# A change to a kernel

A Trainium2 kernel in Tile for eight cores. Each change is traced through the code before it is run; then its result is given, and at the end why.

## The inputs

From the reference program:

~~~python
kernel_name = 'mk_xattn_ffn_d1_seqx_r8_a5a2f4'
~~~

The reference program's inputs, by name, type and shape, before any split over the cores:

~~~text
x: bfloat16 [4, 256, 256]
ctx_512: bfloat16 [4, 512, 64]
L0_xattn_Wq: bfloat16 [256, 256]
L0_xattn_Wkv_expand: bfloat16 [512, 64]
L0_xattn_Wout: bfloat16 [256, 256]
L0_ffn_gate_w: bfloat16 [16, 256]
L0_ffn_w_gate: bfloat16 [16, 256, 176]
L0_ffn_w_up: bfloat16 [16, 256, 176]
L0_ffn_w_down: bfloat16 [16, 176, 256]
L0_ffn_sw_gate: bfloat16 [256, 352]
L0_ffn_sw_up: bfloat16 [256, 352]
L0_ffn_sw_down: bfloat16 [352, 256]
~~~

## The kernel

This version passes the check below.

~~~python
import numpy as np
import ml_dtypes
import concourse.bass as bass
import concourse.tile as tile
from concourse import mybir
F32 = mybir.dt.float32
BF = mybir.dt.bfloat16
ALU = mybir.AluOpType
ACT = mybir.ActivationFunctionType
AX = mybir.AxisListType
NEG = -1.0e30
def input_shard_spec():
    b = (("core_a", "core_b"), None, None)
    return {"x": b, "ctx_512": b}
def _consts():
    bf = ml_dtypes.bfloat16
    ident = np.eye(128, dtype=np.float32)
    mask = np.zeros((2, 128, 256), np.float32)
    i = np.arange(128)[:, None]
    k = np.arange(256)[None, :]
    for h in range(2):
        mask[h] = np.where(k <= 2 * i + h, 0.0, NEG)
    amat = np.zeros((8, 128, 8, 128), np.float32)
    ip = np.arange(128)[:, None]
    it = np.arange(128)[None, :]
    for c in range(8):
        b, h = c // 2, c % 2
        for r in range(8):
            rb, rh = r // 2, r % 2
            if rb < b:
                amat[c, :, r, :] = 1.0
            elif rb == b:
                amat[c, :, r, :] = (2 * ip + rh < 2 * it + h)
    ex = np.zeros((16, 2816), np.float32)
    for e in range(16):
        ex[e, e * 176:(e + 1) * 176] = 1.0
    return ident.astype(bf), mask.astype(bf), amat.reshape(8, 128, 1024).astype(bf), ex.astype(bf)
def kernel(tc, ins, outs):
    nc = tc.nc
    x, ctx = ins["x"], ins["ctx_512"]
    wq, wkv, wo = ins["L0_xattn_Wq"], ins["L0_xattn_Wkv_expand"], ins["L0_xattn_Wout"]
    gw, wg, wu, wd = ins["L0_ffn_gate_w"], ins["L0_ffn_w_gate"], ins["L0_ffn_w_up"], ins["L0_ffn_w_down"]
    sg, su, sd = ins["L0_ffn_sw_gate"], ins["L0_ffn_sw_up"], ins["L0_ffn_sw_down"]
    out = outs[0]
    c_id, c_mask, c_a, c_ex = _consts()
    d_id = nc.inline_tensor(c_id, name="cident")
    d_mask = nc.inline_tensor(c_mask, name="cmask")
    d_a = nc.inline_tensor(c_a, name="camat")
    d_ex = nc.inline_tensor(c_ex, name="cexp")
    from contextlib import ExitStack
    with ExitStack() as es:
        cp = es.enter_context(tc.sbuf_pool(name="cst", bufs=1))
        wp = es.enter_context(tc.sbuf_pool(name="work", bufs=1))
        lp = es.enter_context(tc.sbuf_pool(name="loop", bufs=3))
        psA = es.enter_context(tc.psum_pool(name="psA", bufs=2))
        psB = es.enter_context(tc.psum_pool(name="psB", bufs=2))
        psC = es.enter_context(tc.psum_pool(name="psC", bufs=1))
        pid = nc.sync.partition_id()
        xs = cp.tile([128, 256], BF, name="xs")
        nc.sync.dma_start(out=xs[:], in_=x[0].rearrange("(i two) c -> i two c", two=2)[:, bass.ds(pid % 2, 1), :].rearrange("i o c -> i (o c)"))
        ident = cp.tile([128, 128], BF, name="ident")
        nc.scalar.dma_start(out=ident[:], in_=d_id[:, :])
        wq_s = cp.tile([128, 2, 256], BF, name="wq_s")
        nc.scalar.dma_start(out=wq_s[:], in_=wq.rearrange("(t p) c -> p t c", p=128))
        ctx_s = cp.tile([128, 2, 64], BF, name="ctx_s")
        nc.scalar.dma_start(out=ctx_s[:], in_=ctx[0, 0:256, :].rearrange("(t p) c -> p t c", p=128))
        wkv_s = cp.tile([128, 4, 64], BF, name="wkv_s")
        nc.scalar.dma_start(out=wkv_s[:], in_=wkv.rearrange("(t p) c -> p t c", p=128))
        mask = cp.tile([128, 256], BF, name="mask")
        nc.sync.dma_start(out=mask[:], in_=d_mask.rearrange("a p c -> p a c")[:, bass.ds(pid % 2, 1), :].rearrange("p o c -> p (o c)"))
        wo_s = cp.tile([128, 2, 256], BF, name="wo_s")
        nc.scalar.dma_start(out=wo_s[:], in_=wo.rearrange("(t p) c -> p t c", p=128))
        gw_s = cp.tile([16, 256], BF, name="gw_s")
        nc.scalar.dma_start(out=gw_s[:], in_=gw[:, :])
        amat = cp.tile([128, 8, 128], BF, name="amat")
        nc.sync.dma_start(out=amat[:].rearrange("p a b -> p (a b)"), in_=d_a.rearrange("a p c -> p a c")[:, bass.ds(pid, 1), :].rearrange("p o c -> p (o c)"))
        ex = cp.tile([16, 2816], BF, name="ex")
        nc.sync.dma_start(out=ex[:], in_=d_ex[:, :])
        NI = 3168
        wg_s = cp.tile([128, 2, NI], BF, name="wg_s")
        wu_s = cp.tile([128, 2, NI], BF, name="wu_s")
        wd_s = cp.tile([128, 25, 256], BF, name="wd_s")
        for t in range(2):
            nc.sync.dma_start(out=wg_s[:, t, 2816:], in_=sg[t * 128:(t + 1) * 128, :])
            nc.sync.dma_start(out=wu_s[:, t, 2816:], in_=su[t * 128:(t + 1) * 128, :])
        for t in range(2):
            nc.sync.dma_start(out=wg_s[:, t, 0:2816].rearrange("p (e i) -> p e i", e=16), in_=wg[:, t * 128:(t + 1) * 128, :].rearrange("e p i -> p e i"))
            nc.sync.dma_start(out=wu_s[:, t, 0:2816].rearrange("p (e i) -> p e i", e=16), in_=wu[:, t * 128:(t + 1) * 128, :].rearrange("e p i -> p e i"))
        nc.sync.dma_start(out=wd_s[:, 0:22, :], in_=wd.rearrange("e i c -> (e i) c").rearrange("(j p) c -> p j c", p=128))
        nc.sync.dma_start(out=wd_s[:, 22:24, :], in_=sd[0:256, :].rearrange("(j p) c -> p j c", p=128))
        nc.sync.dma_start(out=wd_s[0:96, 24, :], in_=sd[256:352, :])
        eps = cp.tile([128, 1], F32, name="eps")
        nc.vector.memset(eps[:], -0.5)
        def transp(dst, src, npart_in, nfree_in):
            p = psB.tile([128, 256], BF, name="tp")
            nc.tensor.transpose(p[0:nfree_in, 0:npart_in], src, ident[0:npart_in, 0:npart_in])
            nc.vector.tensor_copy(dst, p[0:nfree_in, 0:npart_in] if dst.shape[-1] == npart_in else p[0:nfree_in, 0:npart_in])
        wqT = cp.tile([128, 2, 16, 32], BF, name="wqT")
        nc.vector.memset(wqT[:].rearrange("p a b c -> p (a b c)"), 0.0)
        for ot in range(2):
            for kt in range(2):
                p = psB.tile([128, 128], BF, name="tp")
                nc.tensor.transpose(p[:], wq_s[:, ot, kt * 128:(kt + 1) * 128], ident[:])
                nc.vector.tensor_copy(wqT[:, kt, ot * 8:(ot + 1) * 8, 0:16], p[:].rearrange("p (a b) -> p a b", a=8))
        wkT = cp.tile([64, 16, 32], BF, name="wkT")
        wvT = cp.tile([64, 256], BF, name="wvT")
        nc.vector.memset(wkT[:].rearrange("p b c -> p (b c)"), 0.0)
        for ot in range(4):
            p = psB.tile([128, 128], BF, name="tp")
            nc.tensor.transpose(p[0:64, :], wkv_s[:, ot, :], ident[:])
            if ot < 2:
                nc.vector.tensor_copy(wkT[:, ot * 8:(ot + 1) * 8, 0:16], p[0:64, :].rearrange("p (a b) -> p a b", a=8))
            else:
                nc.vector.tensor_copy(wvT[:, (ot - 2) * 128:(ot - 1) * 128], p[0:64, :])
        ctxT = cp.tile([64, 256], BF, name="ctxT")
        for t in range(2):
            p = psB.tile([128, 128], BF, name="tp")
            nc.tensor.transpose(p[0:64, :], ctx_s[:, t, :], ident[:])
            nc.vector.tensor_copy(ctxT[:, t * 128:(t + 1) * 128], p[0:64, :])
        woT = cp.tile([128, 2, 256], BF, name="woT")
        for ot in range(2):
            for kt in range(2):
                p = psB.tile([128, 128], BF, name="tp")
                nc.tensor.transpose(p[:], wo_s[:, ot, kt * 128:(kt + 1) * 128], ident[:])
                nc.vector.tensor_copy(woT[:, kt, ot * 128:(ot + 1) * 128], p[:])
        gwT = cp.tile([128, 2, 16], BF, name="gwT")
        for kt in range(2):
            p = psB.tile([128, 128], BF, name="tp")
            nc.tensor.transpose(p[:, 0:16], gw_s[:, kt * 128:(kt + 1) * 128], ident[0:16, 0:16])
            nc.vector.tensor_copy(gwT[:, kt, :], p[:, 0:16])
        def rstd_of(src, nm):
            st = wp.tile([128, 6], F32, name=nm + "st")
            nc.vector.bn_stats(st[:], src)
            mv = wp.tile([128, 2], F32, name=nm + "mv")
            nc.vector.bn_aggr(mv[:], st[:])
            ve = wp.tile([128, 1], F32, name=nm + "ve")
            nc.vector.tensor_scalar(ve[:], mv[:, 1:2], 1e-5, None, ALU.add)
            rs = wp.tile([128, 1], F32, name=nm + "rs")
            nc.gpsimd.tensor_tensor(rs[:], ve[:], eps[:], ALU.pow)
            return mv, rs
        mv1, rs1 = rstd_of(xs[:], "l1")
        hl = wp.tile([128, 256], BF, name="hl")
        nc.vector.tensor_scalar(hl[:], xs[:], mv1[:, 0:1], rs1[:], ALU.subtract, ALU.mult)
        hlT = wp.tile([128, 2, 128], BF, name="hlT")
        for kt in range(2):
            p = psB.tile([128, 128], BF, name="tp")
            nc.tensor.transpose(p[:], hl[:, kt * 128:(kt + 1) * 128], ident[:])
            nc.vector.tensor_copy(hlT[:, kt, :], p[:])
        qT = wp.tile([128, 4, 128], BF, name="qT")
        kT = wp.tile([128, 4, 256], BF, name="kT")
        v = wp.tile([128, 2, 256], BF, name="v")
        for t in range(4):
            p = psA.tile([128, 256], F32, name="mm")
            nc.tensor.matmul(p[:], wkT[:, 4 * t:4 * t + 4, :].rearrange("p a b -> p (a b)"), ctxT[:], start=True, stop=True)
            nc.vector.tensor_copy(kT[:, t, :], p[:])
        for t in range(2):
            p = psA.tile([128, 256], F32, name="mm")
            nc.tensor.matmul(p[:], ctxT[:, t * 128:(t + 1) * 128], wvT[:], start=True, stop=True)
            nc.vector.tensor_copy(v[:, t, :], p[:])
        for t in range(4):
            p = psA.tile([128, 256], F32, name="mm")
            for kt in range(2):
                nc.tensor.matmul(p[:, 0:128], wqT[:, kt, 4 * t:4 * t + 4, :].rearrange("p a b -> p (a b)"), hlT[:, kt, :], start=(kt == 0), stop=(kt == 1))
            nc.vector.tensor_scalar(qT[:, t, :], p[:, 0:128], 0.25, None, ALU.mult)
        ops = psC.tile([128, 256], F32, name="ops")
        nm = wp.tile([128, 16], F32, name="nm")
        sm = wp.tile([128, 16], F32, name="sm")
        for h in range(16):
            t, j = h // 4, h % 4
            r = slice(32 * j, 32 * j + 16)
            p = psA.tile([128, 256], F32, name="mm")
            nc.tensor.matmul(p[:], ident[:], mask[:], start=True, stop=False)
            nc.tensor.matmul(p[:], qT[r, t, :], kT[r, t, :], start=False, stop=True)
            nc.vector.tensor_reduce(nm[:, h:h + 1], p[:], AX.X, ALU.max, negate=True)
            pe = lp.tile([128, 256], BF, name="pe")
            nc.scalar.activation(pe[:], p[:], ACT.Exp, bias=nm[:, h:h + 1], accum_out=sm[:, h:h + 1])
            tp = psB.tile([128, 2, 128], BF, name="tp2")
            for kb in range(2):
                nc.tensor.transpose(tp[:, kb, :], pe[:, kb * 128:(kb + 1) * 128], ident[:])
            pT = lp.tile([128, 2, 128], BF, name="pT")
            nc.vector.tensor_copy(pT[:], tp[:])
            for kb in range(2):
                nc.tensor.matmul(ops[:, 16 * h:16 * h + 16], pT[:, kb, :], v[:, kb, 16 * h:16 * h + 16], start=(kb == 0), stop=(kb == 1))
        ri = wp.tile([128, 16], F32, name="ri")
        nc.vector.reciprocal(ri[:], sm[:])
        at = wp.tile([128, 16, 16], BF, name="at")
        nc.vector.tensor_tensor(at[:], ops[:].rearrange("p (a b) -> p a b", a=16), ri[:].unsqueeze(2).broadcast_to([128, 16, 16]), ALU.mult)
        atT = wp.tile([128, 2, 128], BF, name="atT")
        atf = at[:].rearrange("p a b -> p (a b)")
        for kt in range(2):
            p = psB.tile([128, 128], BF, name="tp")
            nc.tensor.transpose(p[:], atf[:, kt * 128:(kt + 1) * 128], ident[:])
            nc.vector.tensor_copy(atT[:, kt, :], p[:])
        p = psA.tile([128, 256], F32, name="mm")
        for kt in range(2):
            nc.tensor.matmul(p[:], atT[:, kt, :], woT[:, kt, :], start=(kt == 0), stop=(kt == 1))
        x2 = wp.tile([128, 256], F32, name="x2")
        nc.vector.tensor_tensor(x2[:], xs[:], p[:], ALU.add)
        mv2, rs2 = rstd_of(x2[:], "l2")
        h32 = wp.tile([128, 256], F32, name="h32")
        nc.vector.tensor_scalar(h32[:], x2[:], mv2[:, 0:1], rs2[:], ALU.subtract, ALU.mult)
        hh = wp.tile([128, 2, 256], BF, name="hh")
        nc.vector.tensor_copy(hh[:, 0, :], h32[:])
        nc.vector.tensor_tensor(hh[:, 1, :], h32[:], hh[:, 0, :], ALU.subtract)
        hT = wp.tile([128, 2, 2, 128], BF, name="hT")
        for s in range(2):
            for kt in range(2):
                p = psB.tile([128, 128], BF, name="tp")
                nc.tensor.transpose(p[:], hh[:, s, kt * 128:(kt + 1) * 128], ident[:])
                nc.vector.tensor_copy(hT[:, s, kt, :], p[:])
        lg = psA.tile([128, 256], F32, name="mm")
        n = 0
        for s in range(2):
            for kt in range(2):
                nc.tensor.matmul(lg[:, 0:16], hT[:, s, kt, :], gwT[:, kt, :], start=(n == 0), stop=(n == 3))
                n += 1
        ls = wp.tile([128, 16], F32, name="ls")
        nc.vector.tensor_copy(ls[:], lg[:, 0:16])
        m8 = wp.tile([128, 8], F32, name="m8")
        nc.vector.max(m8[:], ls[:])
        nmx = wp.tile([128, 1], F32, name="nmx")
        nc.vector.tensor_scalar(nmx[:], m8[:, 0:1], -1.0, None, ALU.mult)
        e16 = wp.tile([128, 16], F32, name="e16")
        z = wp.tile([128, 1], F32, name="z")
        nc.scalar.activation(e16[:], ls[:], ACT.Exp, bias=nmx[:], accum_out=z[:])
        nc.vector.tensor_copy(m8[:, 4:8], m8[:, 0:4])
        rp = wp.tile([128, 16], F32, name="rp")
        nc.vector.memset(m8[:, 4:8], 3.0e38)
        nc.vector.match_replace(rp[:], m8[:], ls[:], 3.2e38)
        mk = wp.tile([128, 16], BF, name="mk")
        nc.vector.tensor_scalar(mk[:], rp[:], 3.1e38, None, ALU.is_ge)
        em = wp.tile([128, 16], F32, name="em")
        s4 = wp.tile([128, 1], F32, name="s4")
        nc.vector.scalar_tensor_tensor(em[:], e16[:], 1.0, mk[:], ALU.mult, ALU.mult, accum_out=s4[:])
        dn = wp.tile([128, 1], F32, name="dn")
        nc.vector.scalar_tensor_tensor(dn[:], z[:], 1e-20, s4[:], ALU.mult, ALU.add)
        rd = wp.tile([128, 1], F32, name="rd")
        nc.vector.reciprocal(rd[:], dn[:])
        mall = wp.tile([128, 8, 16], BF, name="mall")
        with tc.collective(replica_groups=[list(range(8))], shared_outs=[mall[:]], sems=1) as cc:
            (recv,) = cc.sems
            inc = cc.remote_dma_broadcast_einops(mall[:], mk[:], remote_sem=recv, repeat="R p f -> S p R f")
            cc.wait_inc(recv, inc, acquire=[mall[:]])
        rk = psA.tile([128, 256], F32, name="mm")
        for r in range(8):
            nc.tensor.matmul(rk[:, 0:16], amat[:, r, :], mall[:, r, :], start=(r == 0), stop=(r == 7))
        kp = wp.tile([128, 16], F32, name="kp")
        nc.vector.scalar_tensor_tensor(kp[:], rk[:, 0:16], 127.5, em[:], ALU.is_lt, ALU.mult)
        wt = wp.tile([128, 16], BF, name="wt")
        nc.vector.tensor_scalar(wt[:], kp[:], rd[:], None, ALU.mult)
        wT = wp.tile([16, 128], BF, name="wT")
        p = psB.tile([128, 128], BF, name="tp")
        nc.tensor.transpose(p[0:16, :], wt[:], ident[:])
        nc.vector.tensor_copy(wT[:], p[0:16, :])
        yps = psC.tile([128, 256], F32, name="yps")
        tiles = [22, 23, 24] + list(range(22))
        for n, jt in enumerate(tiles):
            np_ = 96 if jt == 24 else 128
            g = psA.tile([128, 256], F32, name="mm")
            for kt in range(2):
                nc.tensor.matmul(g[0:np_, 0:128], wg_s[:, kt, jt * 128:jt * 128 + np_], hT[:, 0, kt, :], start=(kt == 0), stop=(kt == 1))
            for kt in range(2):
                nc.tensor.matmul(g[0:np_, 128:256], wu_s[:, kt, jt * 128:jt * 128 + np_], hT[:, 0, kt, :], start=(kt == 0), stop=(kt == 1))
            s_ = lp.tile([128, 128], BF, name="sil")
            nc.scalar.activation(s_[0:np_, :], g[0:np_, 0:128], ACT.Silu)
            t_ = lp.tile([128, 128], BF, name="tmid")
            nc.vector.tensor_tensor(t_[0:np_, :], s_[0:np_, :], g[0:np_, 128:256], ALU.mult)
            if jt < 22:
                wx = psB.tile([128, 128], F32, name="tp2")
                nc.tensor.matmul(wx[:], ex[:, jt * 128:(jt + 1) * 128], wT[:], start=True, stop=True)
                m_ = lp.tile([128, 128], BF, name="mid")
                nc.vector.tensor_tensor(m_[:], t_[:], wx[:], ALU.mult)
            else:
                m_ = t_
            nc.tensor.matmul(yps[:], m_[0:np_, :], wd_s[0:np_, jt, :], start=(n == 0), stop=(n == 24))
        yo = wp.tile([128, 256], BF, name="yo")
        nc.vector.tensor_tensor(yo[:], yps[:], x2[:], ALU.add)
        yall = wp.tile([128, 8, 256], BF, name="yall")
        with tc.collective(replica_groups=[list(range(8))], shared_outs=[yall[:]], sems=1) as cc:
            (recv,) = cc.sems
            inc = cc.remote_dma_broadcast_einops(yall[:], yo[:], remote_sem=recv, repeat="R p f -> S p R f")
            cc.wait_inc(recv, inc, acquire=[yall[:]])
        nc.sync.dma_start(out=out.rearrange("b (i h) c -> i b h c", h=2), in_=yall[:].rearrange("i (b h) c -> i b h c", h=2))
~~~

## The check

Each version is built for the chip and then run in the instruction-level simulator with its race detector on. The run must end, and the outputs must be finite and agree with the reference within bounds. A version can fail by a data race, a semaphore race, a deadlock, NaN or inf, wrong values, a read of memory that it has not written, or a refusal by the build. The simulator fills memory that was never written with NaN and refuses most reads of bytes that still belong to an earlier tile. Tile gives a tile its slot at its first write; tiles of one tag take their slots in the order in which the code first writes them, while other ready work may be reordered; a deadlock over slots is found when the kernel is built.

## Change 1, to the kernel above

~~~diff
--- before.py
+++ after.py
@@ -1,40 +1,38 @@
+from contextlib import ExitStack
+import ml_dtypes
 import numpy as np
-import ml_dtypes
 import concourse.bass as bass
-import concourse.tile as tile
 from concourse import mybir
 F32 = mybir.dt.float32
 BF = mybir.dt.bfloat16
 ALU = mybir.AluOpType
 ACT = mybir.ActivationFunctionType
-AX = mybir.AxisListType
-NEG = -1.0e30
+BIG = 3.0e38
 def input_shard_spec():
     b = (("core_a", "core_b"), None, None)
     return {"x": b, "ctx_512": b}
 def _consts():
     bf = ml_dtypes.bfloat16
-    ident = np.eye(128, dtype=np.float32)
-    mask = np.zeros((2, 128, 256), np.float32)
-    i = np.arange(128)[:, None]
-    k = np.arange(256)[None, :]
+    p = np.arange(128)
+    bundle = np.zeros((128, 128 + 8 + 256), np.float32)
+    bundle[:, 0:128] = np.eye(128)
+    bundle[:, 128:136] = p[:, None] // 16 == np.arange(8)[None, :]
+    for eg in range(2):
+        for e in range(16):
+            bundle[e, 136 + eg * 128:136 + (eg + 1) * 128] = 8 * eg + p // 16 == e
+    mask = np.zeros((128, 2, 64), np.float32)
     for h in range(2):
-        mask[h] = np.where(k <= 2 * i + h, 0.0, NEG)
-    amat = np.zeros((8, 128, 8, 128), np.float32)
-    ip = np.arange(128)[:, None]
-    it = np.arange(128)[None, :]
+        mask[:, h, :] = p[:, None] <= 2 * np.arange(64)[None, :] + h
+    amat = np.zeros((128, 8, 8, 128), np.float32)
     for c in range(8):
         b, h = c // 2, c % 2
         for r in range(8):
             rb, rh = r // 2, r % 2
             if rb < b:
-                amat[c, :, r, :] = 1.0
+                amat[:, c, r, :] = 1.0
             elif rb == b:
-                amat[c, :, r, :] = (2 * ip + rh < 2 * it + h)
-    ex = np.zeros((16, 2816), np.float32)
-    for e in range(16):
-        ex[e, e * 176:(e + 1) * 176] = 1.0
-    return ident.astype(bf), mask.astype(bf), amat.reshape(8, 128, 1024).astype(bf), ex.astype(bf)
+                amat[:, c, r, :] = 2 * p[:, None] + rh < 2 * p[None, :] + h
+    return bundle.astype(bf), mask.astype(bf), amat.reshape(128, 8, 1024).astype(bf)
 def kernel(tc, ins, outs):
     nc = tc.nc
     x, ctx = ins["x"], ins["ctx_512"]
@@ -42,240 +40,291 @@
     gw, wg, wu, wd = ins["L0_ffn_gate_w"], ins["L0_ffn_w_gate"], ins["L0_ffn_w_up"], ins["L0_ffn_w_down"]
     sg, su, sd = ins["L0_ffn_sw_gate"], ins["L0_ffn_sw_up"], ins["L0_ffn_sw_down"]
     out = outs[0]
-    c_id, c_mask, c_a, c_ex = _consts()
-    d_id = nc.inline_tensor(c_id, name="cident")
+    c_b, c_mask, c_a = _consts()
+    d_b = nc.inline_tensor(c_b, name="cbundle")
     d_mask = nc.inline_tensor(c_mask, name="cmask")
     d_a = nc.inline_tensor(c_a, name="camat")
-    d_ex = nc.inline_tensor(c_ex, name="cexp")
-    from contextlib import ExitStack
     with ExitStack() as es:
         cp = es.enter_context(tc.sbuf_pool(name="cst", bufs=1))
-        wp = es.enter_context(tc.sbuf_pool(name="work", bufs=1))
-        lp = es.enter_context(tc.sbuf_pool(name="loop", bufs=3))
-        psA = es.enter_context(tc.psum_pool(name="psA", bufs=2))
-        psB = es.enter_context(tc.psum_pool(name="psB", bufs=2))
-        psC = es.enter_context(tc.psum_pool(name="psC", bufs=1))
+        lp = es.enter_context(tc.sbuf_pool(name="loop", bufs=2))
+        psT = es.enter_context(tc.psum_pool(name="psT", bufs=2))
+        psB = es.enter_context(tc.psum_pool(name="psB", bufs=4))
+        psO = es.enter_context(tc.psum_pool(name="psO", bufs=1))
+        def sb(shape, dt, name):
+            return cp.tile(shape, dt, name=name)
         pid = nc.sync.partition_id()
-        xs = cp.tile([128, 256], BF, name="xs")
+        xs = sb([128, 256], BF, "xs")
         nc.sync.dma_start(out=xs[:], in_=x[0].rearrange("(i two) c -> i two c", two=2)[:, bass.ds(pid % 2, 1), :].rearrange("i o c -> i (o c)"))
-        ident = cp.tile([128, 128], BF, name="ident")
-        nc.scalar.dma_start(out=ident[:], in_=d_id[:, :])
-        wq_s = cp.tile([128, 2, 256], BF, name="wq_s")
-        nc.scalar.dma_start(out=wq_s[:], in_=wq.rearrange("(t p) c -> p t c", p=128))
-        ctx_s = cp.tile([128, 2, 64], BF, name="ctx_s")
+        bun = sb([128, 392], BF, "bun")
+        nc.scalar.dma_start(out=bun[:], in_=d_b[:, :])
+        ident, hm = bun[:, 0:128], bun[:, 128:136]
+        ctx_s = sb([128, 2, 64], BF, "ctx_s")
         nc.scalar.dma_start(out=ctx_s[:], in_=ctx[0, 0:256, :].rearrange("(t p) c -> p t c", p=128))
-        wkv_s = cp.tile([128, 4, 64], BF, name="wkv_s")
+        wkv_s = sb([128, 4, 64], BF, "wkv_s")
         nc.scalar.dma_start(out=wkv_s[:], in_=wkv.rearrange("(t p) c -> p t c", p=128))
-        mask = cp.tile([128, 256], BF, name="mask")
-        nc.sync.dma_start(out=mask[:], in_=d_mask.rearrange("a p c -> p a c")[:, bass.ds(pid % 2, 1), :].rearrange("p o c -> p (o c)"))
-        wo_s = cp.tile([128, 2, 256], BF, name="wo_s")
-        nc.scalar.dma_start(out=wo_s[:], in_=wo.rearrange("(t p) c -> p t c", p=128))
-        gw_s = cp.tile([16, 256], BF, name="gw_s")
-        nc.scalar.dma_start(out=gw_s[:], in_=gw[:, :])
-        amat = cp.tile([128, 8, 128], BF, name="amat")
-        nc.sync.dma_start(out=amat[:].rearrange("p a b -> p (a b)"), in_=d_a.rearrange("a p c -> p a c")[:, bass.ds(pid, 1), :].rearrange("p o c -> p (o c)"))
-        ex = cp.tile([16, 2816], BF, name="ex")
-        nc.sync.dma_start(out=ex[:], in_=d_ex[:, :])
-        NI = 3168
-        wg_s = cp.tile([128, 2, NI], BF, name="wg_s")
-        wu_s = cp.tile([128, 2, NI], BF, name="wu_s")
-        wd_s = cp.tile([128, 25, 256], BF, name="wd_s")
-        for t in range(2):
-            nc.sync.dma_start(out=wg_s[:, t, 2816:], in_=sg[t * 128:(t + 1) * 128, :])
-            nc.sync.dma_start(out=wu_s[:, t, 2816:], in_=su[t * 128:(t + 1) * 128, :])
-        for t in range(2):
-            nc.sync.dma_start(out=wg_s[:, t, 0:2816].rearrange("p (e i) -> p e i", e=16), in_=wg[:, t * 128:(t + 1) * 128, :].rearrange("e p i -> p e i"))
-            nc.sync.dma_start(out=wu_s[:, t, 0:2816].rearrange("p (e i) -> p e i", e=16), in_=wu[:, t * 128:(t + 1) * 128, :].rearrange("e p i -> p e i"))
-        nc.sync.dma_start(out=wd_s[:, 0:22, :], in_=wd.rearrange("e i c -> (e i) c").rearrange("(j p) c -> p j c", p=128))
+        wq_s = sb([128, 2, 256], BF, "wq_s")
+        nc.sync.dma_start(out=wq_s[:], in_=wq.rearrange("(t p) c -> p t c", p=128))
+        mask = sb([128, 64], BF, "mask")
+        nc.sync.dma_start(out=mask[:], in_=d_mask[:, bass.ds(pid % 2, 1), :].rearrange("p o c -> p (o c)"))
+        gw_s = sb([16, 256], BF, "gw_s")
+        nc.sync.dma_start(out=gw_s[:], in_=gw[:, :])
+        wo_s = sb([128, 2, 256], BF, "wo_s")
+        nc.sync.dma_start(out=wo_s[:], in_=wo.rearrange("(t p) c -> p t c", p=128))
+        sg_s = sb([128, 2, 384], BF, "sg_s")
+        su_s = sb([128, 2, 384], BF, "su_s")
+        wg_s = sb([128, 16, 2, 176], BF, "wg_s")
+        wu_s = sb([128, 16, 2, 176], BF, "wu_s")
+        wd_s = sb([128, 25, 256], BF, "wd_s")
+        for t in (sg_s, su_s):
+            nc.gpsimd.memset(t[:, :, 352:384], 0.0)
+        nc.gpsimd.memset(wd_s[96:128, 24, :], 0.0)
+        nc.sync.dma_start(out=sg_s[:, :, 0:352], in_=sg.rearrange("(p k) i -> p k i", k=2))
+        nc.sync.dma_start(out=su_s[:, :, 0:352], in_=su.rearrange("(p k) i -> p k i", k=2))
+        for eg in range(2):
+            for w_s, w in ((wg_s, wg), (wu_s, wu)):
+                nc.sync.dma_start(
+                    out=w_s[:, 8 * eg:8 * eg + 8].rearrange("p e k i -> p e (k i)"),
+                    in_=w[8 * eg:8 * eg + 8].rearrange("e (p k) i -> p e (k i)", k=2))
+        amat = sb([128, 8, 128], BF, "amat")
+        nc.sync.dma_start(out=amat[:].rearrange("p a b -> p (a b)"), in_=d_a[:, bass.ds(pid, 1), :].rearrange("p o c -> p (o c)"))
         nc.sync.dma_start(out=wd_s[:, 22:24, :], in_=sd[0:256, :].rearrange("(j p) c -> p j c", p=128))
         nc.sync.dma_start(out=wd_s[0:96, 24, :], in_=sd[256:352, :])
-        eps = cp.tile([128, 1], F32, name="eps")
-        nc.vector.memset(eps[:], -0.5)
-        def transp(dst, src, npart_in, nfree_in):
-            p = psB.tile([128, 256], BF, name="tp")
-            nc.tensor.transpose(p[0:nfree_in, 0:npart_in], src, ident[0:npart_in, 0:npart_in])
-            nc.vector.tensor_copy(dst, p[0:nfree_in, 0:npart_in] if dst.shape[-1] == npart_in else p[0:nfree_in, 0:npart_in])
-        wqT = cp.tile([128, 2, 16, 32], BF, name="wqT")
-        nc.vector.memset(wqT[:].rearrange("p a b c -> p (a b c)"), 0.0)
-        for ot in range(2):
-            for kt in range(2):
-                p = psB.tile([128, 128], BF, name="tp")
-                nc.tensor.transpose(p[:], wq_s[:, ot, kt * 128:(kt + 1) * 128], ident[:])
-                nc.vector.tensor_copy(wqT[:, kt, ot * 8:(ot + 1) * 8, 0:16], p[:].rearrange("p (a b) -> p a b", a=8))
-        wkT = cp.tile([64, 16, 32], BF, name="wkT")
-        wvT = cp.tile([64, 256], BF, name="wvT")
-        nc.vector.memset(wkT[:].rearrange("p b c -> p (b c)"), 0.0)
-        for ot in range(4):
-            p = psB.tile([128, 128], BF, name="tp")
-            nc.tensor.transpose(p[0:64, :], wkv_s[:, ot, :], ident[:])
-            if ot < 2:
-                nc.vector.tensor_copy(wkT[:, ot * 8:(ot + 1) * 8, 0:16], p[0:64, :].rearrange("p (a b) -> p a b", a=8))
-            else:
-                nc.vector.tensor_copy(wvT[:, (ot - 2) * 128:(ot - 1) * 128], p[0:64, :])
-        ctxT = cp.tile([64, 256], BF, name="ctxT")
-        for t in range(2):
-            p = psB.tile([128, 128], BF, name="tp")
-            nc.tensor.transpose(p[0:64, :], ctx_s[:, t, :], ident[:])
-            nc.vector.tensor_copy(ctxT[:, t * 128:(t + 1) * 128], p[0:64, :])
-        woT = cp.tile([128, 2, 256], BF, name="woT")
-        for ot in range(2):
-            for kt in range(2):
-                p = psB.tile([128, 128], BF, name="tp")
-                nc.tensor.transpose(p[:], wo_s[:, ot, kt * 128:(kt + 1) * 128], ident[:])
-                nc.vector.tensor_copy(woT[:, kt, ot * 128:(ot + 1) * 128], p[:])
-        gwT = cp.tile([128, 2, 16], BF, name="gwT")
-        for kt in range(2):
-            p = psB.tile([128, 128], BF, name="tp")
-            nc.tensor.transpose(p[:, 0:16], gw_s[:, kt * 128:(kt + 1) * 128], ident[0:16, 0:16])
-            nc.vector.tensor_copy(gwT[:, kt, :], p[:, 0:16])
+        for el in range(8):
+            nc.sync.dma_start(
+                out=wd_s[16 * el:16 * el + 16, 0:22, :].rearrange("p (g j) c -> p g j c", g=2),
+                in_=wd.rearrange("(g l) (j i) c -> l i g j c", l=8, i=16)[el])
+        mhalf = sb([128, 1], F32, "mhalf")
+        nc.gpsimd.memset(mhalf[:], -0.5)
+        vaug = sb([128, 2, 16, 17], BF, "vaug")
+        nc.gpsimd.memset(vaug[:, :, :, 16:17], 1.0)
+        pt1 = [sb([128, 8, 128], BF, f"pt1_{i}") for i in range(2)]
+        for i in range(2):
+            nc.gpsimd.memset(pt1[i][:, :, 0:64], 0.0)
+        wpad = sb([128, 128], BF, "wpad")
+        nc.gpsimd.memset(wpad[:], 0.0)
+        ls = sb([128, 20], F32, "ls")
+        nc.gpsimd.memset(ls[:, 16:20], -BIG)
+        t8 = sb([128, 8], F32, "t8")
+        nc.gpsimd.memset(t8[:, 4:8], -BIG)
+        def tr_bank(name="tr"):
+            return psT.tile([128, 1024], BF, name=name)
+        tk = tr_bank()
+        for t in range(4):
+            nc.tensor.transpose(tk[0:64, t * 128:(t + 1) * 128], wkv_s[:, t, :], ident)
+        for t in range(2):
+            nc.tensor.transpose(tk[0:64, 512 + t * 128:512 + (t + 1) * 128], ctx_s[:, t, :], ident)
+        kvT = sb([64, 768], BF, "kvT")
+        nc.scalar.copy(kvT[:], tk[0:64, 0:768])
+        ctxT = kvT[:, 512:768]
+        kps = psB.tile([128, 512], F32, name="big")
+        for t in range(2):
+            nc.tensor.matmul(kps[:, t * 256:(t + 1) * 256], kvT[:, t * 128:(t + 1) * 128], ctxT, start=True, stop=True)
+        kT = sb([128, 2, 256], BF, "kT")
+        nc.scalar.copy(kT[:].rearrange("p a b -> p (a b)"), kps[:])
+        vps = psB.tile([128, 512], F32, name="big")
+        for t in range(2):
+            nc.tensor.matmul(vps[:, t * 256:(t + 1) * 256], ctxT[:, t * 128:(t + 1) * 128], kvT[:, 256:512], start=True, stop=True)
+        nc.scalar.copy(vaug[:, :, :, 0:16], vps[:].rearrange("p (t h d) -> p t h d", t=2, h=16))
         def rstd_of(src, nm):
-            st = wp.tile([128, 6], F32, name=nm + "st")
+            st = sb([128, 6], F32, nm + "st")
             nc.vector.bn_stats(st[:], src)
-            mv = wp.tile([128, 2], F32, name=nm + "mv")
+            mv = sb([128, 2], F32, nm + "mv")
             nc.vector.bn_aggr(mv[:], st[:])
-            ve = wp.tile([128, 1], F32, name=nm + "ve")
+            ve = sb([128, 1], F32, nm + "ve")
             nc.vector.tensor_scalar(ve[:], mv[:, 1:2], 1e-5, None, ALU.add)
-            rs = wp.tile([128, 1], F32, name=nm + "rs")
-            nc.gpsimd.tensor_tensor(rs[:], ve[:], eps[:], ALU.pow)
+            rs = sb([128, 1], F32, nm + "rs")
+            nc.gpsimd.tensor_tensor(rs[:], ve[:], mhalf[:], ALU.pow)
             return mv, rs
         mv1, rs1 = rstd_of(xs[:], "l1")
-        hl = wp.tile([128, 256], BF, name="hl")
+        hl = sb([128, 256], BF, "hl")
         nc.vector.tensor_scalar(hl[:], xs[:], mv1[:, 0:1], rs1[:], ALU.subtract, ALU.mult)
-        hlT = wp.tile([128, 2, 128], BF, name="hlT")
-        for kt in range(2):
-            p = psB.tile([128, 128], BF, name="tp")
-            nc.tensor.transpose(p[:], hl[:, kt * 128:(kt + 1) * 128], ident[:])
-            nc.vector.tensor_copy(hlT[:, kt, :], p[:])
-        qT = wp.tile([128, 4, 128], BF, name="qT")
-        kT = wp.tile([128, 4, 256], BF, name="kT")
-        v = wp.tile([128, 2, 256], BF, name="v")
-        for t in range(4):
-            p = psA.tile([128, 256], F32, name="mm")
-            nc.tensor.matmul(p[:], wkT[:, 4 * t:4 * t + 4, :].rearrange("p a b -> p (a b)"), ctxT[:], start=True, stop=True)
-            nc.vector.tensor_copy(kT[:, t, :], p[:])
-        for t in range(2):
-            p = psA.tile([128, 256], F32, name="mm")
-            nc.tensor.matmul(p[:], ctxT[:, t * 128:(t + 1) * 128], wvT[:], start=True, stop=True)
-            nc.vector.tensor_copy(v[:, t, :], p[:])
-        for t in range(4):
-            p = psA.tile([128, 256], F32, name="mm")
-            for kt in range(2):
-                nc.tensor.matmul(p[:, 0:128], wqT[:, kt, 4 * t:4 * t + 4, :].rearrange("p a b -> p (a b)"), hlT[:, kt, :], start=(kt == 0), stop=(kt == 1))
-            nc.vector.tensor_scalar(qT[:, t, :], p[:, 0:128], 0.25, None, ALU.mult)
-        ops = psC.tile([128, 256], F32, name="ops")
-        nm = wp.tile([128, 16], F32, name="nm")
-        sm = wp.tile([128, 16], F32, name="sm")
-        for h in range(16):
-            t, j = h // 4, h % 4
-            r = slice(32 * j, 32 * j + 16)
-            p = psA.tile([128, 256], F32, name="mm")
-            nc.tensor.matmul(p[:], ident[:], mask[:], start=True, stop=False)
-            nc.tensor.matmul(p[:], qT[r, t, :], kT[r, t, :], start=False, stop=True)
-            nc.vector.tensor_reduce(nm[:, h:h + 1], p[:], AX.X, ALU.max, negate=True)
-            pe = lp.tile([128, 256], BF, name="pe")
-            nc.scalar.activation(pe[:], p[:], ACT.Exp, bias=nm[:, h:h + 1], accum_out=sm[:, h:h + 1])
-            tp = psB.tile([128, 2, 128], BF, name="tp2")
-            for kb in range(2):
-                nc.tensor.transpose(tp[:, kb, :], pe[:, kb * 128:(kb + 1) * 128], ident[:])
-            pT = lp.tile([128, 2, 128], BF, name="pT")
-            nc.vector.tensor_copy(pT[:], tp[:])
-            for kb in range(2):
-                nc.tensor.matmul(ops[:, 16 * h:16 * h + 16], pT[:, kb, :], v[:, kb, 16 * h:16 * h + 16], start=(kb == 0), stop=(kb == 1))
-        ri = wp.tile([128, 16], F32, name="ri")
-        nc.vector.reciprocal(ri[:], sm[:])
-        at = wp.tile([128, 16, 16], BF, name="at")
-        nc.vector.tensor_tensor(at[:], ops[:].rearrange("p (a b) -> p a b", a=16), ri[:].unsqueeze(2).broadcast_to([128, 16, 16]), ALU.mult)
-        atT = wp.tile([128, 2, 128], BF, name="atT")
+        tq = tr_bank()
+        for ot in range(2):
+            for kt in range(2):
+                nc.tensor.transpose(tq[:, kt * 256 + ot * 128:kt * 256 + ot * 128 + 128], wq_s[:, ot, kt * 128:(kt + 1) * 128], ident)
+        wqT = sb([128, 2, 256], BF, "wqT")
+        nc.vector.tensor_copy(wqT[:].rearrange("p a b -> p (a b)"), tq[:, 0:512])
+        th = tr_bank()
+        for kt in range(2):
+            nc.tensor.transpose(th[:, kt * 128:(kt + 1) * 128], hl[:, kt * 128:(kt + 1) * 128], ident)
+        hlT = sb([128, 2, 128], BF, "hlT")
+        nc.vector.tensor_copy(hlT[:].rearrange("p a b -> p (a b)"), th[:, 0:256])
+        qps = psB.tile([128, 512], F32, name="big")
+        for ot in range(2):
+            for kt in range(2):
+                nc.tensor.matmul(qps[:, ot * 128:(ot + 1) * 128], wqT[:, kt, ot * 128:(ot + 1) * 128], hlT[:, kt, :], start=(kt == 0), stop=(kt == 1))
+        qT = sb([128, 2, 128], BF, "qT")
+        nc.vector.tensor_copy(qT[:].rearrange("p a b -> p (a b)"), qps[:, 0:256])
+        qx = sb([128, 2, 8, 128], BF, "qx")
+        for t in range(2):
+            for j in range(8):
+                nc.vector.tensor_scalar(qx[:, t, j, :], qT[:, t, :], hm[:, j:j + 1], None, ALU.mult)
+        oT = psO.tile([128, 16, 17], F32, name="oT")
+        at = sb([128, 16, 16], BF, "at")
+        ri = sb([128, 16], F32, "ri")
+        atT = sb([128, 2, 128], BF, "atT")
+        woTB = sb([128, 2, 272], BF, "woTB")
+        y = psO.tile([128, 272], F32, name="y")
+        mb = mask[:].unsqueeze(1)
+        for t in range(2):
+            pt0 = lp.tile([128, 8, 128], BF, name="pt0")
+            for q4 in range(2):
+                s = psB.tile([128, 512], F32, name="big")
+                nc.tensor.matmul(s[:], kT[:, t, 0:128], qx[:, t, 4 * q4:4 * q4 + 4, :].rearrange("p a b -> p (a b)"), start=True, stop=True)
+                dst = pt0[:, 4 * q4:4 * q4 + 4, :]
+                nc.scalar.activation(dst.rearrange("p a b -> p (a b)"), s[:], ACT.Exp, scale=0.25)
+                nc.vector.tensor_tensor(dst[:, :, 0:64], dst[:, :, 0:64], mb.broadcast_to([128, 4, 64]), ALU.mult)
+            s = psB.tile([128, 512], F32, name="big")
+            nc.tensor.matmul(s[:].rearrange("p (a b) -> p a b", a=8), kT[:, t, 128:256], qx[:, t, :, 64:128], start=True, stop=True)
+            nc.scalar.activation(pt1[t][:, :, 64:128], s[:].rearrange("p (a b) -> p a b", a=8), ACT.Exp, scale=0.25)
+            nc.vector.tensor_tensor(pt1[t][:, :, 64:128], pt1[t][:, :, 64:128], mb.broadcast_to([128, 8, 64]), ALU.mult)
+            for j in range(8):
+                h = 8 * t + j
+                nc.tensor.matmul(oT[:, h, :], pt0[:, j, :], vaug[:, 0, h, :], start=True, stop=False)
+                nc.tensor.matmul(oT[:, h, :], pt1[t][:, j, :], vaug[:, 1, h, :], start=False, stop=True)
+            hs = slice(8 * t, 8 * t + 8)
+            nc.vector.reciprocal(ri[:, hs], oT[:, hs, 16])
+            nc.vector.tensor_tensor(at[:, hs, :], oT[:, hs, 0:16], ri[:, hs].unsqueeze(2).broadcast_to([128, 8, 16]), ALU.mult)
+        tw = tr_bank()
+        for ot in range(2):
+            for kt in range(2):
+                nc.tensor.transpose(tw[:, kt * 256 + ot * 128:kt * 256 + ot * 128 + 128], wo_s[:, ot, kt * 128:(kt + 1) * 128], ident)
+        nc.scalar.copy(woTB[:, :, 0:256], tw[:, 0:512].rearrange("p (a b) -> p a b", a=2))
+        gst = sb([16, 6], F32, "gst")
+        nc.vector.bn_stats(gst[:], gw_s[:])
+        gmv = sb([16, 2], F32, "gmv")
+        nc.vector.bn_aggr(gmv[:], gst[:])
+        g32 = sb([16, 256], F32, "g32")
+        nc.vector.tensor_scalar(g32[:], gw_s[:], gmv[:, 0:1], None, ALU.subtract)
+        ghl = sb([16, 2, 256], BF, "ghl")
+        nc.vector.tensor_copy(ghl[:, 0, :], g32[:])
+        nc.vector.tensor_tensor(ghl[:, 1, :], g32[:], ghl[:, 0, :], ALU.subtract)
+        tg = tr_bank()
+        for s_ in range(2):
+            for kt in range(2):
+                nc.tensor.transpose(tg[:, (2 * s_ + kt) * 16:(2 * s_ + kt + 1) * 16], ghl[:, s_, kt * 128:(kt + 1) * 128], ident[0:16, 0:16])
+        for kt in range(2):
+            nc.tensor.transpose(tg[:, 256 + kt * 128:256 + (kt + 1) * 128], xs[:, kt * 128:(kt + 1) * 128], ident)
+        gT = sb([128, 2, 2, 16], BF, "gT")
+        nc.vector.tensor_copy(gT[:].rearrange("p a b c -> p (a b c)"), tg[:, 0:64])
+        xT = sb([128, 2, 128], BF, "xT")
+        nc.vector.tensor_copy(xT[:].rearrange("p a b -> p (a b)"), tg[:, 256:512])
+        bps = psB.tile([128, 512], F32, name="big")
+        for ot in range(2):
+            n = 0
+            for s_ in range(2):
+                for ct in range(2):
+                    nc.tensor.matmul(bps[:, ot * 16:ot * 16 + 16], wo_s[:, ct, ot * 128:(ot + 1) * 128], gT[:, s_, ct, :], start=(n == 0), stop=(n == 3))
+                    n += 1
+        nc.vector.tensor_copy(woTB[:, :, 256:272], bps[:, 0:32].rearrange("p (a b) -> p a b", a=2))
+        nc.tensor.matmul(y[:, 0:256], ident, xs[:], start=True, stop=False, skip_group_check=True)
+        for s_ in range(2):
+            for kt in range(2):
+                nc.tensor.matmul(y[:, 256:272], xT[:, kt, :], gT[:, s_, kt, :], start=False, stop=False, skip_group_check=True)
         atf = at[:].rearrange("p a b -> p (a b)")
-        for kt in range(2):
-            p = psB.tile([128, 128], BF, name="tp")
-            nc.tensor.transpose(p[:], atf[:, kt * 128:(kt + 1) * 128], ident[:])
-            nc.vector.tensor_copy(atT[:, kt, :], p[:])
-        p = psA.tile([128, 256], F32, name="mm")
-        for kt in range(2):
-            nc.tensor.matmul(p[:], atT[:, kt, :], woT[:, kt, :], start=(kt == 0), stop=(kt == 1))
-        x2 = wp.tile([128, 256], F32, name="x2")
-        nc.vector.tensor_tensor(x2[:], xs[:], p[:], ALU.add)
-        mv2, rs2 = rstd_of(x2[:], "l2")
-        h32 = wp.tile([128, 256], F32, name="h32")
-        nc.vector.tensor_scalar(h32[:], x2[:], mv2[:, 0:1], rs2[:], ALU.subtract, ALU.mult)
-        hh = wp.tile([128, 2, 256], BF, name="hh")
-        nc.vector.tensor_copy(hh[:, 0, :], h32[:])
-        nc.vector.tensor_tensor(hh[:, 1, :], h32[:], hh[:, 0, :], ALU.subtract)
-        hT = wp.tile([128, 2, 2, 128], BF, name="hT")
-        for s in range(2):
-            for kt in range(2):
-                p = psB.tile([128, 128], BF, name="tp")
-                nc.tensor.transpose(p[:], hh[:, s, kt * 128:(kt + 1) * 128], ident[:])
-                nc.vector.tensor_copy(hT[:, s, kt, :], p[:])
-        lg = psA.tile([128, 256], F32, name="mm")
-        n = 0
-        for s in range(2):
-            for kt in range(2):
-                nc.tensor.matmul(lg[:, 0:16], hT[:, s, kt, :], gwT[:, kt, :], start=(n == 0), stop=(n == 3))
-                n += 1
-        ls = wp.tile([128, 16], F32, name="ls")
-        nc.vector.tensor_copy(ls[:], lg[:, 0:16])
-        m8 = wp.tile([128, 8], F32, name="m8")
-        nc.vector.max(m8[:], ls[:])
-        nmx = wp.tile([128, 1], F32, name="nmx")
-        nc.vector.tensor_scalar(nmx[:], m8[:, 0:1], -1.0, None, ALU.mult)
-        e16 = wp.tile([128, 16], F32, name="e16")
-        z = wp.tile([128, 1], F32, name="z")
-        nc.scalar.activation(e16[:], ls[:], ACT.Exp, bias=nmx[:], accum_out=z[:])
-        nc.vector.tensor_copy(m8[:, 4:8], m8[:, 0:4])
-        rp = wp.tile([128, 16], F32, name="rp")
-        nc.vector.memset(m8[:, 4:8], 3.0e38)
-        nc.vector.match_replace(rp[:], m8[:], ls[:], 3.2e38)
-        mk = wp.tile([128, 16], BF, name="mk")
-        nc.vector.tensor_scalar(mk[:], rp[:], 3.1e38, None, ALU.is_ge)
-        em = wp.tile([128, 16], F32, name="em")
-        s4 = wp.tile([128, 1], F32, name="s4")
-        nc.vector.scalar_tensor_tensor(em[:], e16[:], 1.0, mk[:], ALU.mult, ALU.mult, accum_out=s4[:])
-        dn = wp.tile([128, 1], F32, name="dn")
-        nc.vector.scalar_tensor_tensor(dn[:], z[:], 1e-20, s4[:], ALU.mult, ALU.add)
-        rd = wp.tile([128, 1], F32, name="rd")
-        nc.vector.reciprocal(rd[:], dn[:])
-        mall = wp.tile([128, 8, 16], BF, name="mall")
+        ta = tr_bank()
+        for kt in range(2):
+            nc.tensor.transpose(ta[:, kt * 128:(kt + 1) * 128], atf[:, kt * 128:(kt + 1) * 128], ident)
+        nc.vector.tensor_copy(atT[:].rearrange("p a b -> p (a b)"), ta[:, 0:256])
+        for kt in range(2):
+            nc.tensor.matmul(y[:], atT[:, kt, :], woTB[:, kt, :], start=False, stop=(kt == 1), skip_group_check=True)
+        mv2, rs2 = rstd_of(y[:, 0:256], "l2")
+        hh = sb([128, 2, 128], BF, "hh")
+        nc.vector.tensor_scalar(hh[:].rearrange("t k p -> t p k"), y[:, 0:256].rearrange("t (p k) -> t p k", k=2), mv2[:, 0:1], rs2[:], ALU.subtract, ALU.mult)
+        t2 = tr_bank()
+        for kt in range(2):
+            nc.tensor.transpose(t2[:, kt * 128:(kt + 1) * 128], hh[:, kt, :], ident)
+        hT = sb([128, 2, 128], BF, "hT")
+        nc.vector.tensor_copy(hT[:].rearrange("p a b -> p (a b)"), t2[:, 0:256])
+        nc.vector.tensor_copy(ls[:, 0:16], y[:, 256:272])
+        m8 = sb([128, 8], F32, "m8")
+        nc.vector.max(m8[:], ls[:, 0:16])
+        nc.vector.tensor_copy(t8[:, 0:4], m8[:, 0:4])
+        rp = sb([128, 20], F32, "rp")
+        nc.vector.match_replace(rp[:], t8[:], ls[:], BIG)
+        mk = sb([128, 16], BF, "mk")
+        nc.vector.tensor_scalar(mk[:], rp[:, 0:16], BIG, None, ALU.is_ge)
+        mall = sb([128, 8, 16], BF, "mall")
         with tc.collective(replica_groups=[list(range(8))], shared_outs=[mall[:]], sems=1) as cc:
             (recv,) = cc.sems
             inc = cc.remote_dma_broadcast_einops(mall[:], mk[:], remote_sem=recv, repeat="R p f -> S p R f")
             cc.wait_inc(recv, inc, acquire=[mall[:]])
-        rk = psA.tile([128, 256], F32, name="mm")
+        nmx = sb([128, 1], F32, "nmx")
+        nc.vector.tensor_scalar(nmx[:], m8[:, 0:1], rs2[:], -1.0, ALU.mult, ALU.mult)
+        e16 = sb([128, 16], F32, "e16")
+        z = sb([128, 1], F32, "z")
+        nc.scalar.activation(e16[:], ls[:, 0:16], ACT.Exp, bias=nmx[:], scale=rs2[:], accum_out=z[:])
+        em = sb([128, 16], F32, "em")
+        s4 = sb([128, 1], F32, "s4")
+        nc.vector.scalar_tensor_tensor(em[:], e16[:], 1.0, mk[:], ALU.mult, ALU.mult, accum_out=s4[:])
+        dn = sb([128, 1], F32, "dn")
+        nc.vector.scalar_tensor_tensor(dn[:], z[:], 1e-20, s4[:], ALU.mult, ALU.add)
+        rd = sb([128, 1], F32, "rd")
+        nc.vector.reciprocal(rd[:], dn[:])
+        emr = sb([128, 16], F32, "emr")
+        nc.vector.tensor_scalar(emr[:], em[:], rd[:], None, ALU.mult)
+        groups = [[22, 23, 24]] + [[g * 11 + i for i in ib] for g in range(2) for ib in ((0, 1, 2, 3), (4, 5, 6, 7), (8, 9, 10))]
+        mids = []
+        def lhs(ws, ss, t, kt):
+            if t >= 22:
+                return ss[:, kt, (t - 22) * 128:(t - 21) * 128]
+            g, i = t // 11, t % 11
+            return ws[:, 8 * g:8 * g + 8, kt, 16 * i:16 * i + 16]
+        def gate_up(gi):
+            ts = groups[gi]
+            n = len(ts)
+            gp = psB.tile([128, 512], F32, name="big")
+            up = psB.tile([128, 512], F32, name="big")
+            for dst, ws, ss in ((gp, wg_s, sg_s), (up, wu_s, su_s)):
+                for k, t in enumerate(ts):
+                    for kt in range(2):
+                        nc.tensor.matmul(dst[:, k * 128:(k + 1) * 128], lhs(ws, ss, t, kt), hT[:, kt, :], start=(kt == 0), stop=(kt == 1))
+            sl = lp.tile([128, 512], BF, name="sil")
+            nc.scalar.activation(sl[:, 0:n * 128], gp[:, 0:n * 128], ACT.Silu)
+            m = sb([128, 4, 128], BF, f"mid{gi}")
+            nc.vector.tensor_tensor(m[:, 0:n, :].rearrange("p a b -> p (a b)"), sl[:, 0:n * 128], up[:, 0:n * 128], ALU.mult)
+            mids.append(m)
+        def down(gi, last=False):
+            ts = groups[gi]
+            n = len(ts)
+            m = mids[gi]
+            if gi > 0:
+                m2 = sb([128, 4, 128], BF, f"midw{gi}")
+                nc.vector.tensor_tensor(m2[:, 0:n, :], m[:, 0:n, :], wx[:, ts[0] // 11, :].unsqueeze(1).broadcast_to([128, n, 128]), ALU.mult)
+                m = m2
+            for k, t in enumerate(ts):
+                nc.tensor.matmul(y[:, 0:256], m[:, k, :], wd_s[:, t, :], start=False, stop=(last and k == n - 1), skip_group_check=True)
+        for gi in range(3):
+            gate_up(gi)
+        rk = psO.tile([128, 16, 17], F32, name="oT")
+        rkf = rk[:, 0, 0:16]
         for r in range(8):
-            nc.tensor.matmul(rk[:, 0:16], amat[:, r, :], mall[:, r, :], start=(r == 0), stop=(r == 7))
-        kp = wp.tile([128, 16], F32, name="kp")
-        nc.vector.scalar_tensor_tensor(kp[:], rk[:, 0:16], 127.5, em[:], ALU.is_lt, ALU.mult)
-        wt = wp.tile([128, 16], BF, name="wt")
-        nc.vector.tensor_scalar(wt[:], kp[:], rd[:], None, ALU.mult)
-        wT = wp.tile([16, 128], BF, name="wT")
-        p = psB.tile([128, 128], BF, name="tp")
-        nc.tensor.transpose(p[0:16, :], wt[:], ident[:])
-        nc.vector.tensor_copy(wT[:], p[0:16, :])
-        yps = psC.tile([128, 256], F32, name="yps")
-        tiles = [22, 23, 24] + list(range(22))
-        for n, jt in enumerate(tiles):
-            np_ = 96 if jt == 24 else 128
-            g = psA.tile([128, 256], F32, name="mm")
-            for kt in range(2):
-                nc.tensor.matmul(g[0:np_, 0:128], wg_s[:, kt, jt * 128:jt * 128 + np_], hT[:, 0, kt, :], start=(kt == 0), stop=(kt == 1))
-            for kt in range(2):
-                nc.tensor.matmul(g[0:np_, 128:256], wu_s[:, kt, jt * 128:jt * 128 + np_], hT[:, 0, kt, :], start=(kt == 0), stop=(kt == 1))
-            s_ = lp.tile([128, 128], BF, name="sil")
-            nc.scalar.activation(s_[0:np_, :], g[0:np_, 0:128], ACT.Silu)
-            t_ = lp.tile([128, 128], BF, name="tmid")
-            nc.vector.tensor_tensor(t_[0:np_, :], s_[0:np_, :], g[0:np_, 128:256], ALU.mult)
-            if jt < 22:
-                wx = psB.tile([128, 128], F32, name="tp2")
-                nc.tensor.matmul(wx[:], ex[:, jt * 128:(jt + 1) * 128], wT[:], start=True, stop=True)
-                m_ = lp.tile([128, 128], BF, name="mid")
-                nc.vector.tensor_tensor(m_[:], t_[:], wx[:], ALU.mult)
-            else:
-                m_ = t_
-            nc.tensor.matmul(yps[:], m_[0:np_, :], wd_s[0:np_, jt, :], start=(n == 0), stop=(n == 24))
-        yo = wp.tile([128, 256], BF, name="yo")
-        nc.vector.tensor_tensor(yo[:], yps[:], x2[:], ALU.add)
-        yall = wp.tile([128, 8, 256], BF, name="yall")
+            nc.tensor.matmul(rkf, amat[:, r, :], mall[:, r, :], start=(r == 0), stop=(r == 7))
+        nc.vector.scalar_tensor_tensor(wpad[:, 0:16], rkf, 127.5, emr[:], ALU.is_lt, ALU.mult)
+        tw2 = tr_bank()
+        nc.tensor.transpose(tw2[:, 0:128], wpad[:], ident)
+        wT = sb([128, 128], BF, "wT")
+        nc.vector.tensor_copy(wT[:], tw2[:, 0:128])
+        wxp = psO.tile([128, 16, 17], F32, name="oT")
+        wxf = wxp[:].rearrange("p a b -> p (a b)")
+        for eg in range(2):
+            nc.tensor.matmul(wxf[:, eg * 128:(eg + 1) * 128], bun[:, 136 + eg * 128:136 + (eg + 1) * 128], wT[:], start=True, stop=True)
+        wx = sb([128, 2, 128], BF, "wx")
+        nc.vector.tensor_copy(wx[:].rearrange("p a b -> p (a b)"), wxf[:, 0:256])
+        down(0)
+        gate_up(3)
+        down(1)
+        gate_up(4)
+        down(2)
+        gate_up(5)
+        down(3)
+        gate_up(6)
+        down(4)
+        down(5)
+        down(6, last=True)
+        yo = sb([128, 256], BF, "yo")
+        nc.vector.tensor_copy(yo[:], y[:, 0:256])
+        yall = sb([128, 8, 256], BF, "yall")
         with tc.collective(replica_groups=[list(range(8))], shared_outs=[yall[:]], sems=1) as cc:
             (recv,) = cc.sems
             inc = cc.remote_dma_broadcast_einops(yall[:], yo[:], remote_sem=recv, repeat="R p f -> S p R f")
~~~

### Trace

1. Hunks in order.
 - `_consts`: a 392-column bundle (identity, head mask, two expert expanders), a 64-column multiplicative mask, and `amat` stored partition-first.
 - Pools: `cst` (1), `loop` (2), PSUM `psT` (2), `psB` (4), `psO` (1).
 - Loads: weights re-laid with c = 2p+k, `wd_s` filled by eight 4-D DMAs, and padding memsets on GpSimd.
 - Projections: transposes batched into `tr` banks.
 - Attention: keys on partitions, no max subtraction, and a ones column for the sum.
 - Wout and router: fused into `y` (272 columns).
 - Top-4: padded `ls` and `t8`.
 - FFN: seven groups through `gate_up`/`down`, accumulating into `y`.
 - The collectives keep their form.

2. PSUM space. `tr` is [128,1024] BF, 2048 bytes, with 2 slots. `big` is 512 F32, 2048 bytes, with 4 slots. `oT` is 16*17*4 = 1088 bytes and `y` is 272*4 = 1088 bytes, one bank each. That makes 2+4+1+1 = 8 banks, exactly the core's eight. In SBUF, `wg_s` and `wu_s` take 11264 bytes each per partition, `wd_s` 12800 and `qx` 4096, so the total is far below the limit.

3. Does a slot ring deadlock?
 - The `tr` order is tk, tq, th, tw, tg, ta, t2, tw2. tw needs two of tk, tq and th to move on, and each ends in one copy. ta needs tw's `nc.scalar.copy(woTB[...])` or tg's two copies. No copy of an earlier tile depends on a later one.
 - `oT` is reused by rk, then wxp. rk needs the last `at` read. wxp's matmul needs `wT`, which needs `wpad`, the only read of rk.
 - `gate_up` holds two of four `big` slots, freed by the Silu and the product. No cycle appears.

4. Attention mask. For keys 0..127 and query i >= 64, 2i+h >= 128 exceeds every key, so only columns 0:64 need the mask `p <= 2*i + h`. For keys 128+p and query 64+i', the condition reduces to p <= 2i'+h, the same table. Queries below 64 reach at most key 127, so `nc.gpsimd.memset(pt1[i][:, :, 0:64], 0.0)` is right for both values of i.

5. Heads. `qx[:, t, j, :]` keeps partitions with p//16 == j. K=128 therefore contracts only head 8t+j, 16 channels. `kT[:, t, 0:128]` gives 128 keys by 4*128 columns, one bank. The second-block matmul has 8*64 = 512 columns. Then `oT[:, h, :]` receives pt0[:, j]^T @ vaug[:, 0, h], plus pt1. For h=0, 7 and 15 the columns are 17h to 17h+16, ending at 271. Column 16 is the sum through the ones memset.

6. Does `start=True` for head 1 damage head 0? By the Trainium skill's PSUM page, the flag clears written-bits of the bank, not data. Head 0's pair has completed by then, so its data remains. The reciprocal of t=0 against t=1's writes is a same-tensor bank pair, which Tile serializes.

7. Does row 0 divide by zero? Query 0 with h=0 still keeps key 0, and exp of a finite score is positive. The missing max subtraction needs scores below about 88 to stay finite. They come from a normalized q at scale 0.25, and nothing printed suggests such a size.

8. Accumulation in `y`. `y[:, 0:256]` with `start=True` clears the bank's bits and writes x. The first `y[:, 256:272]` matmul has `start=False` on clear bits, so it overwrites; the next three add. Could the router matmul be issued first? It needs xT and gT, which come from transposes of the same `xs` plus vector work, while the first needs only `ident` and `xs` and stands earlier in the code. TensorE matmuls complete in program order. `matmul(y[:], atT..., woTB...)` then adds over all 272 columns, whose bits are set.

9. Router algebra. With g centred, x2·(g−mean g) equals (x2−mean x2)·g. The logit is rs2 times this, and rs2 > 0 leaves the top four unchanged. `nmx` is -rs2*max and the Exp uses `scale=rs2[:]`. `bps` contracts wo rows c with gT over ct, giving [input channel, 16], placed by kt as `woTB` needs. Does rounding this product to bf16 flip a choice? The x part keeps high and low halves of g. Only the attention part carries a bf16 relative error, on the scale of `at`'s own rounding. A flip at a near tie remains possible but is not shown.

10. Top-4. `t8[:, 4:8]` and `ls[:, 16:20]` are -BIG, so the four spare matches fall in the padding. The top four become BIG, and `is_ge` compares the same fp32 constant. `ls[:, 0:16]` and `t8[:, 0:4]` are written before `match_replace`.

11. FFN layout.
 - `hh` is written as [t,p,k] from `(p k)`, so hT partition p, slice k is channel 2p+k, matching `e (p k) i -> p e (k i)`.
 - `lhs` for t=0 takes experts 0..7, columns 0:16, so m = 16*el+ii. t=10 takes columns 160:176; t=21 takes experts 8..15, columns 160:176.
 - `wd` with l=8, i=16 gives j=11, so partition 16*el+ii and tile g*11+j match.
 - `wx[p, eg]` selects expert 8*eg+p//16 from the bundle. Rows above 15 are zero in the bundle, and `wpad` is zero there, so no NaN enters.

12. Padding. Tile 24 reads sg_s columns 256:384, with 352:384 memset to 0; wd_s rows 96:128 of tile 24 are memset. Groups of 3 read only `n*128` columns. The unwritten tg[:, 64:256] is never read.

13. Operand legality. Each VectorE instruction has at most one PSUM tensor, such as `up`, `rkf`, `oT` or `y`. GpSimd touches only SBUF. The bf16 pointer `hm[:, j:j+1]` is allowed by the Trainium skill's VectorE page. The `lhsT` with an 8x16 pattern is two free dimensions, and partitions come from dim 0. The `wd_s` DMA is 16x2x11x256 on both sides, four dimensions, with partitions first. Whether the builder balances four dimensions or takes this `lhsT` form is not shown; the Trainium skill does not say.

14. `y` is read by `bn_stats`, `hh` and the `ls` copy before `down(0)` writes it; all are one tensor, so Tile orders them. x2 stays in fp32 PSUM and the seven `down` calls add to it, the last with `stop`. `yo` follows. `mall` and `yall` have their own names in a one-slot pool, so no earlier tenant shares their bytes.

15. Weighing. No certain fault was found. The riskiest new access is the bit-dependent `y[:, 256:272]` accumulation, closed by `matmul(y[:, 0:256], ident, xs[:], start=True, ...)`. The residual doubts are a build refusal on the 4-D DMA and a routing flip. A pass is the forecast.

Verdict before the run: it passes the check (chance of passing: 75 in 100).

### Result

The version was refused by the build.

~~~text
AssertionError: matmul: the stationary operand (lhsT) lowers to [[5632, 128], [352, 8], [1, 16]], which must be a [K, M] pattern with exactly one free dimension (got 3 dims including the partition dim); slice or rearrange lhsT so its free dims merge (the compiler back end: "RHS AP can only have one free dimension")
~~~

## Trying a fix

The message says a stationary operand has three dimensions, `[[5632, 128], [352, 8], [1, 16]]`, where one free dimension is allowed. It comes from `return ws[:, 8 * g:8 * g + 8, kt, 16 * i:16 * i + 16]`: in `wg_s` and `wu_s`, 352 = 2*176 separates experts, so 8 experts by 16 columns cannot merge. Step 13 left this form open. A repair must give 128 columns at one step, with m//16 still the expert, as `wx` needs. Placing k before the experts makes them 176 = 16*11 apart; columns 11*m + i of a group's 1408 then belong to expert m//16, inner column 11*(m%16) + i. `wd` must follow, so its split becomes `(i j)`. Relayout costs no copy and keeps the shared `wx`. The other printed stationary operands have one free dimension.

~~~diff
--- before.py
+++ after.py
@@ -73,6 +73,6 @@
         sg_s = sb([128, 2, 384], BF, "sg_s")
         su_s = sb([128, 2, 384], BF, "su_s")
-        wg_s = sb([128, 16, 2, 176], BF, "wg_s")
-        wu_s = sb([128, 16, 2, 176], BF, "wu_s")
+        wg_s = sb([128, 2, 2816], BF, "wg_s")
+        wu_s = sb([128, 2, 2816], BF, "wu_s")
         wd_s = sb([128, 25, 256], BF, "wd_s")
         for t in (sg_s, su_s):
@@ -83,7 +83,8 @@
         for eg in range(2):
             for w_s, w in ((wg_s, wg), (wu_s, wu)):
-                nc.sync.dma_start(
-                    out=w_s[:, 8 * eg:8 * eg + 8].rearrange("p e k i -> p e (k i)"),
-                    in_=w[8 * eg:8 * eg + 8].rearrange("e (p k) i -> p e (k i)", k=2))
+                for k in range(2):
+                    nc.sync.dma_start(
+                        out=w_s[:, k, 1408 * eg:1408 * (eg + 1)].rearrange("p (e i) -> p e i", e=8),
+                        in_=w[8 * eg:8 * eg + 8].rearrange("e (p k) i -> k p e i", k=2)[k])
         amat = sb([128, 8, 128], BF, "amat")
         nc.sync.dma_start(out=amat[:].rearrange("p a b -> p (a b)"), in_=d_a[:, bass.ds(pid, 1), :].rearrange("p o c -> p (o c)"))
@@ -93,5 +94,5 @@
             nc.sync.dma_start(
                 out=wd_s[16 * el:16 * el + 16, 0:22, :].rearrange("p (g j) c -> p g j c", g=2),
-                in_=wd.rearrange("(g l) (j i) c -> l i g j c", l=8, i=16)[el])
+                in_=wd.rearrange("(g l) (i j) c -> l i g j c", l=8, i=16)[el])
         mhalf = sb([128, 1], F32, "mhalf")
         nc.gpsimd.memset(mhalf[:], -0.5)
@@ -270,5 +271,5 @@
                 return ss[:, kt, (t - 22) * 128:(t - 21) * 128]
             g, i = t // 11, t % 11
-            return ws[:, 8 * g:8 * g + 8, kt, 16 * i:16 * i + 16]
+            return ws[:, kt, 1408 * g:1408 * (g + 1)].rearrange("p (m j) -> p j m", j=11)[:, i, :]
         def gate_up(gi):
             ts = groups[gi]
~~~

The stationary operand becomes 128 partitions by 128 columns at step 11, one free dimension. `wg_s` and `wu_s` keep 11264 bytes per partition, and four weight DMAs become eight of three dimensions. In the `wd` source j and c now merge, which also eases the four-dimension doubt. Gate, up and down name the same inner column. What weighs against a pass is a second fault behind the refusal: the bf16 pointer scalar, the accumulation in `y`, or a routing flip. Chance of passing: 75 in 100.

The patched version passed the check.

The run confirms that the one-free-dimension stationary operand is accepted and that the outputs agree with the reference; the patched version was not run on a chip. The patch cures the fault and adds no order. It gives up the 352-element run per expert in the weight loads: eight DMAs with 176-element runs replace four. The `wd` hunk was not tested alone.

## Why change 1 failed

The deciding rule comes from the build's message: `lhsT` must be a `[K, M]` pattern with exactly one free dimension. Two free dimensions such as the 8 and 16 here merge only where the outer step equals the inner step times the inner count. Before the change, `wg_s[:, kt, jt * 128:jt * 128 + np_]` and its `wu_s` twin took one contiguous run of columns with k outermost, so nothing had to merge.

On a chip. The build refuses this version, so no program exists and nothing reaches a chip.

The trace in hindsight. Step 13 went wrong. It noticed the right operand and wrote that the `lhsT` "with an 8x16 pattern is two free dimensions, and partitions come from dim 0", then left its acceptance as "not shown" and went on. It never wrote out the two steps, which show that the pattern cannot merge.

The printed code held a hint. In the passing kernel the stationary slices are contiguous runs; even `wqT[:, kt, 4 * t:4 * t + 4, :].rearrange("p a b -> p (a b)")` merges, because the inner 32 elements are taken whole.

Step 11 checked that indices agree, which was correct but did not test the operand's form. Step 15 put its build doubt on "the 4-D DMA" and dropped the `lhsT` doubt from step 13. In the patched version j and c of the `wd` source merge, so that load no longer needs four dimensions; whether the old form would have been refused was not run. Step 15's other doubt, a routing flip, did not show as a failure in the patched version.

Step 12 was right that `tg[:, 64:256]` is never read. Step 8 was loose on one source: only `xT` comes from transposes of `xs`, while `gT` comes from transposes of `ghl`, made from `gw_s`. The refusal does not turn on this.

To carry over. When a change re-lays weights and slices them straight into `lhsT`, write out the [step, count] pairs and check that the free dimensions merge into one: the outer step must equal the inner step times the inner count.
